# A change to a kernel

A Trainium2 kernel in raw Bass. Each change is traced through the code before it is run; then its result is given, and at the end why.

## The inputs

From the reference program:

~~~python
kernel_name = 'mk_adaln_ffn_d2_seqx_r4_058f0b'
~~~

The reference program's inputs, by name, type and shape:

~~~text
x: float32 [32, 64, 1024]
itok_B_0_7: int32 [32]
itok_B_78_3631: int32 [32]
L0_cond_W: float32 [1024, 1024]
L0_cond_Wr: float32 [8, 1024]
L0_cond_A: float32 [8, 16, 1024]
L0_cond_B: float32 [8, 1024, 16]
L0_ffn_Wq: float32 [64, 1024]
L0_ffn_Wr: float32 [48, 64]
L0_ffn_aux_keys: float32 [256, 64]
L0_ffn_aux_values: float32 [256, 1024]
L0_ffn_Wvd: float32 [64, 1024]
L0_ffn_Wvu: float32 [1024, 64]
L0_ffn_Wu1: float32 [256, 1024]
L0_ffn_bu1: float32 [256]
L0_ffn_Wu2: float32 [1, 256]
L0_ffn_bu2: float32 [1]
L0_ffn_gate_w1: float32 []
L0_ffn_gate_bias: float32 []
L0_ffn_log_rel: float32 [256]
L1_cond_log_dt: float32 [64]
L1_cond_C: float32 [64, 64, 2]
L1_cond_log_A_real: float32 [64, 64]
L1_cond_A_imag: float32 [64, 64]
L1_cond_D: float32 [64]
L1_ffn_c1_w: float32 [16, 1024]
L1_ffn_c2_w: float32 [3584, 16]
L1_ffn_w1: float32 [3584, 1024]
L1_ffn_w2t: float32 [3584, 1024]
~~~

## The kernel

This version passes the check below. Parts that the changes do not touch are left out, as marked.

~~~python
from contextlib import ExitStack
import numpy as np
import concourse.bass as bass
from concourse import mybir
F32 = mybir.dt.float32
F16 = mybir.dt.float16
I32 = mybir.dt.int32
ALU = mybir.AluOpType
ACT = mybir.ActivationFunctionType
AX_X = mybir.AxisListType.X
P = 128
B, H, L = 32, 64, 1024
TOK = B * H
KT = L // P
GT = 512
NG = TOK // GT
TPG = GT // P
BPT = P // H
HPG = H // NG
NE, RK = 8, 16
BOT, RD, NS = 64, 48, 256
UH = 256
SN = 64
TA, TB = 32, 32
# ... lines 25 to 30 left out
PAIR = 2 * P
STEP = 2
NT = TOK // P
SPC = NT // STEP
ST = STEP * P
# ... lines 36 to 39 left out
S_W = 64.0
S_R = 16.0
TWO_PI = 6.283185
LN2_HI, LN2_LO = 0.693359375, -2.12194440e-4
MAGIC = 12582912.0
# ... lines 45 to 50 stand in the diff
    c[:, C_TA:C_TA + TA] = TB * np.arange(TA)[::-1]
    c[:, C_POS:C_POS + KT] = np.arange(KT)[None] * P + np.arange(P)[::-1, None]
    c[:, C_EXP:C_EXP + NE] = np.arange(NE)
    c[:SN, C_PHA] = 0.25
    c[SN:, C_PHB] = 0.25
    c[:SN, C_SGN] = 1.0
    c[SN:, C_SGN] = -1.0
    c[:, C_ONE] = 1.0
    c[64, C_E64] = 1.0
    c[:, C_ID:] = np.eye(P)
    return c
class Arena:
    def __init__(self, region, words):
        self.region, self.words, self.at = region, words, 0
    def take(self, shape, dt=F32, parts=P):
        n = int(np.prod(shape))
        words = n if dt != F16 else (n + 1) // 2
        words = (words + 7) // 8 * 8
        ap = self.region[0:parts, self.at:self.at + words]
        if dt != F32:
            ap = ap.bitcast(dt)
        ap = ap[:, 0:n]
        self.at += words
        assert self.at <= self.words, (self.at, self.words)
        if len(shape) == 2:
            ap = ap.rearrange("p (a b) -> p a b", a=shape[0])
# ... lines 77 to 84 stand in the diff
        OUT = ctx.enter_context(nc.sbuf_tensor("OUT", [P, KT, TOK], F32))
        XF = ctx.enter_context(nc.sbuf_tensor("XF", [P, KT * TOK], F32))
        WORDS = 20440
        AR = ctx.enter_context(nc.sbuf_tensor("AR", [P, WORDS], F32))
        PS = ctx.enter_context(nc.psum_tensor("PS", [P, 8, 512], F32))
        PSH = PS[:, :, :].bitcast(F16)
        kp = [nc.dram_tensor(n, (H, KROWS), F16).ap() for n in ("taps_hi", "taps_lo")]
        xr = Arena(XF, KT * TOK)
        Wsp = [xr.take([KT, L], F16) for _ in range(2)]
        xsp = [xr.take([KT, GT], F16) for _ in range(2)]
        hsp = [xr.take([KT, GT], F16) for _ in range(2)]
        assert xr.at == KT * TOK
# ... lines 97 to 103 stand in the diff
        z_at = a.at - 2 * L
        z_all = AR[:, z_at:z_at + TOK]
# ... lines 106 to 115 left out
        ones = sq[:, 0:P]
# ... lines 117 to 123 left out
        MK = a.take([2 * NS])
        AV = a.take([2, 2 * BOT])
        SA = a.take([2 * NS])
# ... lines 127 to 134 stand in the diff
        seall = a.take([TOK // P])
        nm = a.take([2])
        v8 = a.take([8])
# ... lines 138 to 146 stand in the diff
        c = Arena(AR, WORDS)
        c.at = u1_at
        wvu32 = c.take([L])
# ... lines 150 to 159 stand in the diff
        w2r = [f.take([RING, L], F16) for _ in range(2)]
        m_at = f.at
# ... lines 162 to 173 left out
        f2.at = w2_at
        toep = [[f2.take([L], F16) for _ in range(2)] for _ in range(4)]
        c1s = [f2.take([KT, C1R], F16) for _ in range(2)]
        id32 = f2.take([P])
        len_i = f2.take([B], I32)
        len_f = f2.take([B])
        posF = f2.take([KT])
        nkf = f2.take([2, NT])
        f2.at = m_at
        y32 = f2.take([2, KT * 2 * B])
        f2.at = mk_at
        ymask = f2.take([KT, 2 * B])
        s_x = sem("x_loaded")
        s_xp = [sem(f"x_piece{i}_loaded") for i in range(KT // 2)]
        s_stage = [sem(f"stage{i}_loaded") for i in range(4)]
# ... lines 189 to 194 stand in the diff
        s_prev = sem("prep_evacuated")
        s_lg = sem("logits_ready")
# ... lines 197 to 206 left out
        s_hev = sem("h0_in_sbuf")
# ... lines 208 to 210 left out
        s_sq = sem("h0_squares_summed")
# ... lines 212 to 218 left out
        s_e = sem("attention_exp_done")
        s_st = sem("token_sums_ready")
        s_str = sem("token_sums_read")
# ... lines 222 to 228 left out
        s_kst = sem("taps_stored")
# ... lines 230 to 234 left out
        s_var = sem("variance_ready")
        s_lv = sem("log_variance_ready")
        s_lvs = sem("log_variance_sums_ready")
# ... lines 238 to 246 left out
        s_eT = sem("attention_turned")
# ... lines 248 to 258 left out
        s_x1 = sem("x1_ready")
        s_uh = sem("x1_hi_made")
        s_ul = sem("x1_lo_made")
        s_lenl = sem("lengths_loaded")
# ... lines 263 to 265 left out
        s_y = sem("y_masked")
# ... lines 267 to 272 left out
        s_a1h = sem("rank_hi_made")
        s_a1l = sem("rank_lo_made")
# ... lines 275 to 280 left out
        s_m = sem("hidden_masked")
        s_mh = sem("hidden_hi_made")
# ... lines 283 to 289 stand in the diff
            (Asp[0], Asp[1], AT.rearrange("(k p) e -> p k e", p=P), [KT, P], S_W),
        ]
        wt = WT.rearrange("(k p) o -> k p o", p=P)
# ... lines 293 to 297 left out
        u1v = Wu1T.rearrange("(k p) e -> p k e", p=P)
        pieces += [(U1[0][:, 4 * i:4 * i + 4, :], U1[1][:, 4 * i:4 * i + 4, :], u1v[:, 4 * i:4 * i + 4, :], [4, UH], 1.0)
                   for i in range(2)]
# ... lines 301 to 307 stand in the diff
        def staged(n, shape):
            s = stage[n % 4][:, 0:int(np.prod(shape))]
            return s.rearrange("p (a b) -> p a b", a=shape[0]) if len(shape) == 2 else s
        def head_of(x, h, n):
            v = x.rearrange("p k (b h) -> p k h b", h=H)
# ... lines 313 to 339 stand in the diff
        def w2_source(it, half):
            return w2[bass.ds(it * P, P), half * 512:half * 512 + 512]
# ... lines 342 to 347 left out
        def chunk_pieces(s, phase, last=False):
# ... lines 349 to 374 left out
        KST_FIRST, KST_GROUP = 32, 32 * HPG
        def tap_rows(i, g, hh):
            src = kp[i][bass.ds(g * HPG + hh, 1), 0:L]
            return bass.AP(tensor=src.tensor, offset=src.offset, ap=[[TB, TA], [1, TB]])
        block = ctx.enter_context(nc.Block())
        @block.sync
        def _(sp):
# ... lines 382 to 390 stand in the diff
                sp.dma_start(staged(n, shape), src).then_inc(s_stage[n % 4], 16)
            sp.wait_ge(s_pz, 2)
            for i in range(2):
                sp.dma_start(kp[i][:, L:KROWS], zpad[0:H, :]).then_inc(s_kst, 16)
            sp.wait_ge(s_pre, 3)
            sp.wait_ge(s_prev, PREV)
            with sp.Fori(0, NG - 1) as g:
                sp.wait_ge(s_xh, XP + g)
                sp.dma_start(OUT[:, :, tok(g + 1)], xv[:, :, tok(g + 1)]).then_inc(s_x, 16)
                sp.wait_ge(s_kc, START + 2 * g + 2)
                for i in range(2):
                    for hh in range(HPG):
                        sp.dma_start(tap_rows(i, g, hh), ksp[i][:, hh, :]).then_inc(s_kst, 16)
            sp.wait_ge(s_kc, START + 2 * NG)
            for i in range(2):
                for hh in range(HPG):
                    sp.dma_start(tap_rows(i, NG - 1, hh), ksp[i][:, hh, :]).then_inc(s_kst, 16)
            sp.wait_ge(s_u, 2 * NG)
            for i in range(2):
# ... lines 410 to 417 stand in the diff
                    src = kp[j][bass.ds(h, 1), 0:L]
                    src = bass.AP(tensor=src.tensor, offset=src.offset, ap=[[1, P], [1, L]])
                    sp.dma_start(toep[i][j], src).then_inc(s_tp[i], 16)
            def piece(n, par, dst, src, first=False):
                if not first:
                    sp.wait_ge(s_fhi, n - 1)
                    sp.wait_ge(s_flo, n - 1)
                sp.dma_start(dst, src).then_inc(s_fst[par], 16)
# ... lines 426 to 436 left out
            def w1_piece(q, par):
                src = w1L[0:1, 0:P, 0:512]
                at = (q // 2) * (P * KT * PAIR) + (2 * (q % 2) + par) * 512
                src = bass.AP(tensor=src.tensor, offset=src.offset + at, ap=[[KT * PAIR, P], [1, 512]])
# ... lines 441 to 463 left out
            for j in range(SPC):
                w = 4 if j < SPC - 1 else 2
                for o in range(0, KT, w):
                    sp.wait_ge(s_oa, START + OP * (SPC * (NC - 1) + j) + (o + w) // 2)
                    sp.dma_start(ov[:, o:o + w, j * ST:j * ST + ST], OUT[:, o:o + w, j * ST:j * ST + ST]).then_inc(s_out, 16)
                    stores += 1
            sp.wait_ge(s_out, 16 * stores)
        @block.tensor
        def _(pe):
            def mm3(dst, lhs, rhs, k, n, more=False):
                (lh, ll), (rh, rl) = lhs, rhs
                pe.matmul(dst, lh, rh, start=(k == 0), stop=False)
# ... lines 476 to 501 stand in the diff
                mm.then_inc(s_z, 1)
            def group(g, is_first=False):
                def x_split(k):
                    if is_first and k % 2 == 0:
                        pe.wait_ge(s_xh, k // 2 + 1)
                        pe.wait_ge(s_xl, k // 2 + 1)
# ... lines 508 to 511 left out
                def lora(o):
                    dst = PS[:, h_bank(o, is_first), :]
# ... lines 514 to 517 left out
                def logits():
                    for t in range(TPG):
                        for k in range(KT):
                            mm = mm3(PS[:, 0, NE * t:NE * t + NE], [x[:, k, t * P:t * P + P] for x in xsp],
                                     [w[:, k, :] for w in Rsp], k, KT)
                    mm.then_inc(s_lg, 1)
                def down(ks=range(KT)):
                    for k in ks:
                        mm = mm3(PS[:, 1, :], [w[:, k, :] for w in Asp], [x[:, k, :] for x in xsp], k, KT)
                    if k == KT - 1:
                        mm.then_inc(s_ha, 1)
                def turn_gates():
                    pe.wait_ge(s_gx, g + 1)
                    for t in range(TPG):
                        mm = pe.transpose(PS[:, 4, t * P:t * P + P], Gx[:, t * P:t * P + P], ident)
                    mm.then_inc(s_gT, 1)
                if is_first:
                    pe.wait_ge(s_shi, N_A)
                    pe.wait_ge(s_slo, N_A)
# ... lines 537 to 548 stand in the diff
                    pe.wait_ge(s_hgh, g + 1)
                    pe.wait_ge(s_hgl, g + 1)
# ... lines 551 to 560 stand in the diff
                    logits()
                    pe.wait_ge(s_scr, START + TPG * g)
                    down()
                    for o in range(KT):
                        pe.wait_ge(s_hev, START + KT * g + o - 1)
# ... lines 566 to 572 left out
                            lora(0)
                        lora(o)
# ... lines 575 to 581 stand in the diff
                    pe.wait_ge(s_hh, KT * g + k + 1)
                    pe.wait_ge(s_hl, KT * g + k + 1)
                    mm = mm3(PS[0:BOT + 1, 5, :], [w[:, k, :] for w in Qsp], [x[:, k, :] for x in hsp], k, KT)
                mm.then_inc(s_q, 1)
                for n in range(2):
                    for k in range(KT):
                        mm = mm3(PS[:, 6 + n, :], [w[:, k, n * P:n * P + P] for w in U1], [x[:, k, :] for x in hsp], k, KT)
                    mm.then_inc(s_u, 1)
                pe.wait_ge(s_qT, g + 1)
                def scores(t):
                    pe.wait_ge(s_scr, START + TPG * g + t - 1)
# ... lines 593 to 597 left out
                for h in range(HPG):
                    mm = pe.matmul(PS[0:TA, 5, h * TB:h * TB + TB], ph[1][:, h, :], ph[0][:, h, :], start=True, stop=True)
# ... lines 600 to 602 left out
                for t in range(TPG):
# ... lines 604 to 607 left out
                    mm = pe.matmul(PS[:, 6, 8 + t:9 + t], gl[:, 1, c], wu2s[:, 1:2], start=False, stop=True)
                mm.then_inc(s_st, 1)
                scores(2)
                scores(3)
            group(0, is_first=True)
            with pe.Fori(1, NG - 1) as g:
                group(g)
# ... lines 615 to 621 stand in the diff
                pe.wait_ge(s_dg, g + 1)
                pe.matmul(PS[:, g, :], ones, diag[g].rearrange("p t c -> p (t c)"), start=True, stop=True).then_inc(s_gb, 1)
            pe.wait_ge(s_wh, 1)
            pe.wait_ge(s_wl, 1)
            with pe.Fori(0, NG) as g:
# ... lines 627 to 636 stand in the diff
            pe.wait_ge(s_ulp, 3 * KT * NG // 4)
            with pe.Fori(0, H // 8) as q:
# ... lines 639 to 645 stand in the diff
                        dst = bank[:, d:KT, i % 2, :]
                        th, tl = [t[:, (KT - 1 - d) * P:(KT - d) * P] for t in toep[i % 4]]
# ... lines 648 to 650 left out
                        mm = pe.matmul(dst, tl, uh, start=False, stop=(d == KT - 1))
                    mm.then_inc(s_cv, 1)
            pe.wait_ge(s_fhi, N_C1)
            pe.wait_ge(s_flo, N_C1)
            pe.wait_ge(s_yh, START + H // 2)
            pe.wait_ge(s_yl, START + H // 2)
            with pe.Fori(0, NG // 2) as g2:
                for j in range(2):
                    pe.wait_ge(s_a1l, START + 2 * g2)
                    for k in range(KT):
                        mm = mm3(PS[0:C1R, 4 + j, :], [w[:, k, :] for w in c1s],
# ... lines 662 to 665 left out
            def inter(n, s, j, t):
                if not first(n):
                    pe.wait_ge(s_mk, STEP * n + t - 1)
                T = STEP * j + t
                pe.matmul(PS[:, t, :], a1s[:, T * P:T * P + P], c2s[:, bass.ds(s * CI * P, CI * P)],
                          start=True, stop=True).then_inc(s_in, 1)
            def hidden(n, phase, j, t):
                if not first(n):
                    pe.wait_ge(s_m, STEP * n + t - 1)
                T, (a_, b_) = STEP * j + t, W1_SLOTS[phase]
                dst = PS[:, 2 + t, :]
                def operands(k):
                    if isinstance(k, int):
                        y = [x[:, k, T * P:T * P + P] for x in fsp]
                        return y, [w[:, a_:b_ + 1:b_ - a_, k, :] for w in w1r]
                    y = [x[:, bass.ds(k, 1), T * P:T * P + P].rearrange("p a b -> p (a b)") for x in fsp]
                    return y, [w[:, a_:b_ + 1:b_ - a_, bass.ds(k, 1), :].rearrange("p s a b -> p s (a b)") for w in w1r]
                (yh, yl), (wh, wl) = operands(0)
                pe.matmul(dst, yh, wh, start=True, stop=False)
                pe.matmul(dst, yh, wl, start=False, stop=False)
                with pe.Fori(1, tiles[T]) as k:
                    (kh, kl), (vh, vl) = operands(k)
                    pe.matmul(dst, kh, vh, start=False, stop=False)
                    pe.matmul(dst, kh, vl, start=False, stop=False)
                    pe.matmul(dst, kl, vh, start=False, stop=False)
                pe.matmul(dst, yl, wh, start=False, stop=True).then_inc(s_g1, 1)
            def turn(n, t):
                pe.wait_ge(s_mh, STEP * n + t + 1)
                pe.wait_ge(s_ml, STEP * n + t + 1)
                if not first(n):
                    pe.wait_ge(s_mTs, STEP * n + t - 1)
                for part in range(2):
                    for i in range(CI):
# ... lines 699 to 712 stand in the diff
                for j in range(SPC):
                    n = SPC * s + j
# ... lines 715 to 720 left out
                    pe.wait_ge(s_mTs, STEP * n + STEP)
                    for o in range(KT):
# ... lines 723 to 727 left out
                        dst = PS[:, 6 + o // 2 % 2, (o % 2) * ST:(o % 2) * ST + ST]
                        for k in range(CI):
                            r = (CI * phase + k) % RING
                            mm = mm3(dst, [w[:, r, o * P:o * P + P] for w in w2r], [msp[j % 2][:, part, k, :] for part in range(2)],
# ... lines 732 to 743 left out
                    chunk(s + j, j)
            chunk(NC - 1, (NC - 1) % BODY, last=True)
# ... lines 746 to 778 stand in the diff
                               PS[:, 6, :].rearrange("p (t n c) -> p n t c", t=2, n=2), ACT.Copy).then_inc(s_eTs, 1)
            def reading(g):
                act.wait_ge(s_z, g + 1)
                act.activation(z_all[:, bass.ds(g * GT, GT)], PS[:, 5, :], ACT.Copy).then_inc(s_zc, 1)
            def group(g, is_first=False, last=False):
# ... lines 784 to 786 left out
                act.activation(gTs, PS[:, 4, :], ACT.Copy).then_inc(s_gTs, 1)
                act.wait_ge(s_hg, g + 1)
                act.activation(hgsp[0], hg32, ACT.Copy).then_inc(s_hgh, 1)
                for o in range(KT):
                    act.wait_ge(s_base, KT * g + o + 1)
                    act.wait_ge(s_oadd, START + KT * g + o - 1)
                    act.wait_ge(s_sq, START + 2 * (KT * g + o - 1))
# ... lines 794 to 812 stand in the diff
                act.wait_ge(s_q, g + 1)
                act.activation(qT[0:BOT + 1, :], PS[0:BOT + 1, 5, :], ACT.Copy).then_inc(s_qT, 1)
                for n in range(2):
                    act.wait_ge(s_u, 2 * g + n + 1)
                    act.activation(gl[:, n, :], PS[:, 6 + n, :], ACT.Gelu_apprx_tanh, bias=bu1s[:, n:n + 1]).then_inc(s_gl, 1)
                for t in range(TPG):
                    act.wait_ge(s_t, TPG * g + t + 1)
# ... lines 820 to 825 stand in the diff
            group(NG - 1, last=True)
            for half in range(2):
                turned_memory(NG - 1, half)
# ... lines 829 to 837 stand in the diff
                act.wait_ge(s_zg, g + 1)
                act.activation(zsp[:, bass.ds(g, 1), :].rearrange("p a t -> p (a t)"), z_all[:, bass.ds(g * GT, GT)],
                               ACT.Copy).then_inc(s_zh, 1)
            for g in range(NG):
                high_memory(g)
            with act.Fori(0, NG) as g:
                for o in range(KT):
                    act.wait_ge(s_x1, START + KT * g + o + 1)
                    act.activation(fsp[0][:, o, tok(g)], OUT[:, o, tok(g)], ACT.Copy).then_inc(s_uh, 1)
            act.wait_ge(s_lenl, 48)
# ... lines 848 to 870 left out
            def first_w2(j):
                tile, half = w2_first[j]
# ... lines 873 to 897 left out
            def chunk(s, phase, last=False):
                what = chunk_pieces(s, phase, last)
                def pieces_of(js):
                    for j in js:
# ... lines 902 to 911 left out
                        ring, _, at = what[j]
# ... lines 913 to 931 left out
        def _(dve):
            done = [0]
            def step(ins):
                ins.then_inc(s_dve, 1)
                done[0] += 1
                dve.wait_ge(s_dve, done[0])
            dve.memset(zpad, 0.0).then_inc(s_pz, 1)
            dve.memset(Dall, 0.0).then_inc(s_pz, 1)
            def lo_piece(n):
                hi, lo, _, shape, scale = pieces[n]
                dve.wait_ge(s_shi, n + 1)
# ... lines 943 to 953 stand in the diff
            done[0] = 1
            dve.wait_ge(s_small, 16 * NSM)
# ... lines 956 to 960 left out
            dve.reciprocal(t_[0], t_[0]).then_inc(s_dsm, 1)
# ... lines 962 to 965 left out
            def wide(ap, n):
                return ap.unsqueeze(2).broadcast_to([P, TPG, n])
# ... lines 968 to 973 stand in the diff
                step(dve.scalar_tensor_tensor(out=Lg, in0=PS[:, 0, 0:TPG * NE].rearrange("p (t e) -> p t e", t=TPG),
                                              scalar=1.0 / S_R, in1=b5[:, TPG * g:TPG * g + TPG, :], op0=ALU.mult, op1=ALU.add))
# ... lines 976 to 1007 left out
                if not last:
                    dve.wait_ge(s_xh, XP + g + 1)
                    dve.tensor_tensor(xsp[1], OUT[:, :, tok(g + 1)], xsp[0], ALU.subtract).then_inc(s_xl, 1)
                for t in range(TPG):
                    dve.wait_ge(s_sc, TPG * g + t + 1)
                    dve.tensor_tensor(SA.rearrange("p (a n) -> p a n", a=2), PS[:, 1 + 3 * (t % 2), :].rearrange("p (a n) -> p a n", a=2),
                                      lrel.unsqueeze(1).broadcast_to([P, 2, NS]), ALU.add).then_inc(s_scr, 1)
                    dve.wait_ge(s_scr, START + TPG * g + t + 1)
                    step(dve.max(v8, SA[:, 0:NS]))
                    dve.wait_ge(s_e, START + TPG * g + t)
                    step(dve.match_replace(tm, v8, SA[:, 0:NS], -3.0e38))
# ... lines 1019 to 1027 stand in the diff
                step(dve.scalar_tensor_tensor(out=kf[:, :, TB - 1], in0=Dall[:, bass.ds(g * HPG, HPG)], scalar=S_W,
                                              in1=kf[:, :, TB - 1], op0=ALU.mult, op1=ALU.add))
                dve.tensor_copy(ksp[0], kf).then_inc(s_kc, 1)
                dve.wait_ge(s_kc, START + 2 * g + 1)
# ... lines 1032 to 1046 stand in the diff
            step(dve.tensor_scalar(gate[:, 5, :], gate[:, 2, :], gate[:, 3, 2:3], 0.5, ALU.mult, ALU.mult))
            step(dve.scalar_tensor_tensor(out=gate[:, 5, :], in0=gate[:, 4, :], scalar=2.5, in1=gate[:, 5, :], op0=ALU.mult, op1=ALU.add))
            step(dve.tensor_scalar(gate[:, 5, :], gate[:, 5, :], 0.0, 5.0, ALU.max, ALU.min))
            step(dve.tensor_scalar(gate[:, 6, :], gate[:, 5, :], -0.5, 1.0 / 1.5, ALU.add, ALU.mult))
            dve.tensor_scalar(gate[:, 6, :], gate[:, 6, :], 0.0, 1.0, ALU.max, ALU.min).then_inc(s_un, 1)
# ... lines 1052 to 1054 left out
            dve.wait_ge(s_e, START + NG * TPG)
# ... lines 1056 to 1062 left out
            dve.scalar_tensor_tensor(out=wvu[1][0:BOT, :], in0=wvu32[0:BOT, :], scalar=S_W, in1=wvu[0][0:BOT, :], op0=ALU.mult,
                                     op1=ALU.subtract).then_inc(s_wl, 1)
            for g in range(NG):
# ... lines 1066 to 1070 left out
                dve.wait_ge(s_zg, g + 1)
                dve.tensor_tensor(zsp[BOT:2 * BOT, g, :], z[BOT:2 * BOT, :], zsp[BOT:2 * BOT, g, :], ALU.subtract).then_inc(s_zl, 1)
# ... lines 1073 to 1083 stand in the diff
            for k in range(KT):
                for c in range(2):
# ... lines 1086 to 1131 left out
            def first_w2(j):
                tile, half = w2_first[j]
# ... lines 1134 to 1173 left out
            def chunk(s, phase, last=False):
                what = chunk_pieces(s, phase, last)
                def pieces_of(js):
                    for j in js:
                        if j < len(what):
                            ring, _, at = what[j]
# ... lines 1180 to 1212 left out
        def _(pool):
            done = [0]
            def step(ins):
                ins.then_inc(s_pool, 1)
                done[0] += 1
                pool.wait_ge(s_pool, done[0])
# ... lines 1219 to 1222 left out
            def fraction(out_, a_, tmp):
                ts(tmp, a_, MAGIC, -MAGIC, ALU.add, ALU.add)
                tt(out_, a_, tmp, ALU.subtract)
# ... lines 1226 to 1232 stand in the diff
            ts(r2, k2, -LN2_HI, 0.0, ALU.mult, ALU.add)
            tt(r2, logs, r2, ALU.add)
# ... lines 1235 to 1326 left out
def kernel(**inputs):
# ... lines 1328 to 1333 left out
    bands2 = np.zeros((C1R, INTER), np.float32)
    for i in range(3):
# ... lines 1336 to 1341 stand in the diff
        "WrT": v["L0_cond_Wr"].T,
        "AT": v["L0_cond_A"].reshape(NE * RK, L).T,
# ... lines 1344 to 1347 left out
        "keysT": v["L0_ffn_aux_keys"].T,
        "valuesT": v["L0_ffn_aux_values"].T,
# ... lines 1350 to 1365 stand in the diff
        "w1L": turned(v["L1_ffn_w1"]).reshape(IT // 2, PAIR, KT, P).transpose(0, 3, 2, 1).reshape(IT // 2, P, KT * PAIR),
# ... lines 1367 to 1373 stand in the diff
    for name, a in arrays.items():
        a = np.ascontiguousarray(a)
# ... lines 1376 to 1381 left out
~~~

## The check

Each version is built for the chip and then run in the instruction-level simulator with its race detector on. The run must end, and the outputs must be finite and agree with the reference within bounds. A version can fail by a data race, a semaphore race, a deadlock, NaN or inf, wrong values, a read of memory that it has not written, or a refusal by the build. The simulator fills memory that was never written with NaN and refuses most reads of bytes that still belong to an earlier tile. The race detector takes semaphore waits and drains, with what follows from them, as order. Queue order serves between TensorE's matmuls and transposes, except in the row-tile case below; on another engine it does not order a compute instruction's write after an earlier compute instruction's read, whatever the distance. It also counts as data races, when nothing orders them, two engines on one PSUM bank and 32-partition quadrant, reads included; two matmuls from different row tiles of one tiling mode into one bank and quadrant; and two Pool instructions in which different Q7 cores both read or both write the same 16 partitions, the cores being counted from each operand's start partition. A wait on an engine's compute instruction covers its earlier compute instructions. Most reads of SBUF or PSUM bytes last written under another tensor's name are refused, padding included.

## Change 1, to the kernel above

~~~diff
--- before.py
+++ after.py
@@ -45,6 +45,11 @@
 BIG = 1.0e30
 C_TB, C_TA, C_POS, C_EXP, C_PHA, C_PHB, C_SGN, C_ONE, C_E64, C_ID = 0, 32, 64, 72, 80, 81, 82, 83, 84, 85
 C_N = C_ID + P
+K_REL = C_N
+K_SCAL = K_REL + NS
+K_BU1, K_WU2 = K_SCAL + 3, K_SCAL + 5
+K_MODE = K_WU2 + 2
+K_N = K_MODE + 5 * H
 def shape_constants():
     c = np.zeros((P, C_N), np.float32)
     c[:, C_TB:C_TB + TB] = np.arange(TB)[::-1]
@@ -77,8 +82,8 @@
         elif len(shape) == 3:
             ap = ap.rearrange("p (a b c) -> p a b c", a=shape[0], b=shape[1])
         return ap
-def build(nc, xT, WT, WrT, AT, BT, WqT, Wr, Wr2T, keysT, valuesT, WvdT, WvuT, Wu1T, bu1, Wu2, bu2, gate_w1,
-          gate_bias, log_rel, log_dt, Cri, lar, aim, Dh, c1P, c2T, w1L, w2, ids, lens, consts, out):
+def build(nc, xT, WT, WrT, AT, BT, WqT, Wr, Wr2T, keysT, valuesT, WvdT, WvuT, Wu1T, packed, Dh, c1P, c2T, w1L, w2, ids,
+          lens, out):
     with ExitStack() as ctx:
         def sem(name):
             return ctx.enter_context(nc.semaphore(name))
@@ -97,7 +102,9 @@
         xr = Arena(XF, KT * TOK)
         fsp = [xr.take([KT, TOK], F16) for _ in range(2)]
         a = Arena(AR, WORDS)
-        cst = a.take([C_N])
+        cst = a.take([K_N])
+        lrel = cst[:, K_REL:K_REL + NS]
+        scal, bu1s, wu2s = cst[:, K_SCAL:K_SCAL + 3], cst[:, K_BU1:K_BU1 + 2], cst[:, K_WU2:K_WU2 + 2]
         stage = [a.take([L]) for _ in range(4)]
         e_g = stage[0].rearrange("p (t n) -> p t n", t=TPG)
         eT = stage[1].rearrange("p (n t) -> p n t", n=2)
@@ -127,8 +134,7 @@
         tm = a.take([NS])
         ph = [a.take([HPG, TB]) for _ in range(3)]
         mg = [a.take([HPG, TB]) for _ in range(2)]
-        lrel = a.take([NS])
-        small = a.take([20, SN])
+        small = a.take([15, H])
         gts = a.take([7, TPG * NE])
         gs = a.take([6, TPG])
         st = a.take([3, TOK // P])
@@ -138,9 +144,6 @@
         gate = a.take([12, NT])
         b5 = gate[:, 0:NE, :].rearrange("p a b -> p (a b)").rearrange("p (t e) -> p t e", t=NT)
         zpad = gate[:, NE:12, :].rearrange("p a b -> p (a b)").bitcast(F16)
-        scal = a.take([8])
-        bu1s = a.take([2])
-        wu2s = a.take([2])
         ids_i = tm[:, 0:TOK // P].bitcast(I32)
         ids_f = tm[:, TOK // P:2 * TOK // P]
         Dall = a.take([H], F32, TA)
@@ -150,10 +153,12 @@
         wvu = [c.take([L], F16) for _ in range(2)]
         ident = cst[:, C_ID:C_ID + P]
         diag = [x.rearrange("p (t c) -> p t c", t=TPG) for x in (gl[:, 0, :], gl[:, 1, :], MK, SA)]
-        logs, exps = small[:, 0:2, :], small[:, 2:4, :]
+        modes = cst[:, K_MODE:K_N].rearrange("p (a h) -> p a h", a=5)
+        logs, exps = modes[:, 0:2, :], small[:, 0:2, :]
         dt_s, are_s = exps[:, 0, :], exps[:, 1, :]
-        aim_s, cr_s, ci_s, R_s, th_s, s1_s, s2_s = (small[:, i, :] for i in range(4, 11))
-        t_ = [small[:, 11 + i, :] for i in range(9)]
+        aim_s, cr_s, ci_s = (modes[:, i, :] for i in range(2, 5))
+        R_s, th_s, s1_s, s2_s = (small[:, i, :] for i in range(2, 6))
+        t_ = [small[:, 6 + i, :] for i in range(9)]
         f = Arena(AR, WORDS)
         w1r = [f.take([RING // 2, KT, PAIR], F16) for _ in range(2)]
         w2_at = f.at
@@ -189,6 +194,7 @@
         s_shi = sem("stage_hi_made")
         s_slo = sem("stage_lo_made")
         s_small = sem("small_loaded")
+        s_fold = sem("folded_operands_loaded")
         s_xh = sem("x_hi_made")
         s_xl = sem("x_lo_made")
         s_pre = sem("prep_product")
@@ -283,7 +289,7 @@
         s_ml = sem("hidden_lo_made")
         s_o = sem("ffn_out_ready")
         s_oa = sem("ffn_out_added")
-        START = 2
+        START = 4
         from_start = [s_str, s_scr, s_hev, s_kc, s_gl, s_oadd, s_sq, s_x1, s_y, s_yh, s_yl, s_a1l, s_oa, s_o, s_e]
         pieces = [
             (Rsp[0], Rsp[1], WrT.rearrange("(k p) e -> p k e", p=P), [KT, NE], S_R),
@@ -301,7 +307,7 @@
         NPC = len(pieces)
         N_A = 2
         XP = KT // 2
-        BANK0 = [2, 3, 5, 6, 7, 2, 3, 5]
+        BANK0 = [2, 3, 5, 6, 7, 2, 3, 2]
         WIDE = 5
         def h_bank(o, is_first):
             return BANK0[o] if is_first else 2 + o % 2
@@ -313,27 +319,19 @@
             return v[:, :, bass.ds(h, n), :] if n > 1 else v[:, :, bass.ds(h, 1), :].rearrange("p k c b -> p k (c b)")
         def tok(g):
             return bass.ds(g * GT, GT)
-        small_loads = [
-            (cst, consts), (bu1s, bu1), (wu2s, Wu2),
-            (scal[:, 0:1], bu2.partition_broadcast(P)), (scal[:, 1:2], gate_w1.partition_broadcast(P)),
-            (scal[:, 2:3], gate_bias.partition_broadcast(P)),
-            (lrel, log_rel.partition_broadcast(P)),
-        ]
         idv = ids.rearrange("(t c) -> c t", c=BPT)
+        small_loads = [(cst, packed), (Dall[TA - 1:TA, :], Dh)]
         small_loads += [(ids_i[H * i:H * i + H, :], idv[i].partition_broadcast(H)) for i in range(BPT)]
-        for half in range(2):
-            r = slice(SN * half, SN * half + SN)
-            small_loads += [(logs[r, 1, :], lar), (aim_s[r, :], aim), (cr_s[r, :], Cri[0]), (ci_s[r, :], Cri[1])]
-        small_loads += [(logs[:, 0, :], log_dt.partition_broadcast(P)), (Dall[TA - 1:TA, :], Dh)]
         vT = OUT[:, :, (NG - 1) * GT:(NG - 1) * GT + NS]
         spare = OUT[:, :, NG * GT - NS:NG * GT]
         fold_keys, fold_rk = spare[0:BOT, 0, :], spare[0:RD, 1, :]
         fold_wr, fold_wr2 = spare[0:RD, 2, 0:BOT], spare[0:BOT, 3, 0:RD]
         vdT = [spare[:, 4 + k // 4, BOT * (k % 4):BOT * (k % 4) + BOT] for k in range(KT)]
+        NSM = len(small_loads)
         small_loads += [(fold_wr, Wr), (fold_wr2, Wr2T), (fold_keys, keysT), (vT, valuesT.rearrange("(k p) n -> p k n", p=P))]
         small_loads += [(spare[:, 4 + i, :].rearrange("p (k e) -> p k e", k=4),
                          WvdT.rearrange("(k p) e -> p k e", p=P)[:, 4 * i:4 * i + 4, :]) for i in range(2)]
-        NSM = len(small_loads)
+        NSF = len(small_loads)
         w1v = w1L.rearrange("t p c -> (t p) c")
         def w1_source(pair, q):
             return w1v[bass.ds(pair * P, P), q * 512:q * 512 + 512]
@@ -382,9 +380,9 @@
             xv = xT.rearrange("(k p) t -> p k t", p=P)
             ov = out.rearrange("(k p) t -> p k t", p=P)
             for n, (hi, lo, src, shape, _) in enumerate(pieces):
-                if N_A <= n < N_A + KT and n % 2 == 0:
-                    k = n - N_A
-                    sp.dma_start(OUT[:, k:k + 2, 0:GT], xv[:, k:k + 2, 0:GT]).then_inc(s_xp[k // 2], 16)
+                if n == N_A:
+                    for k in range(0, KT, 2):
+                        sp.dma_start(OUT[:, k:k + 2, 0:GT], xv[:, k:k + 2, 0:GT]).then_inc(s_xp[k // 2], 16)
                 if n >= 4:
                     sp.wait_ge(s_shi, n - 3)
                     sp.wait_ge(s_slo, n - 3)
@@ -410,8 +408,8 @@
                 sp.dma_start(wvu32[BOT * i:BOT * i + BOT, :], WvuT).then_inc(s_wvu, 16)
             sp.wait_ge(s_aux, KT * NG)
             sp.dma_start(len_i, lens.partition_broadcast(P)).then_inc(s_lenl, 16)
-            sp.dma_start(posF, consts[:, C_POS:C_POS + KT], allow_slow_non_contiguous=True).then_inc(s_lenl, 16)
-            sp.dma_start(id32, consts[:, C_ID:C_ID + P]).then_inc(s_lenl, 16)
+            sp.dma_start(posF, packed[:, C_POS:C_POS + KT], allow_slow_non_contiguous=True).then_inc(s_lenl, 16)
+            sp.dma_start(id32, packed[:, C_ID:C_ID + P], allow_slow_non_contiguous=True).then_inc(s_lenl, 16)
             sp.wait_ge(s_kst, 32 + 32 * HPG * NG)
             def toeplitz(h, i):
                 for j in range(2):
@@ -476,26 +474,28 @@
                 pe.matmul(dst, lh, rl, start=False, stop=False)
                 return pe.matmul(dst, ll, rh, start=False, stop=(k == n - 1 and not more))
             def fold():
-                pe.wait_ge(s_small, 16 * NSM)
+                pe.wait_ge(s_fold, 16 * (NSF - NSM))
                 pe.matmul(PS[0:RD, 4, 0:NS], fold_wr2, fold_keys, start=True, stop=True).then_inc(s_pre, 1)
                 for n in range(2):
                     for k in range(KT):
-                        mm = pe.matmul(PS[:, 1, BOT * n:BOT * n + BOT], vT[:, k, n * P:n * P + P], vdT[k],
+                        mm = pe.matmul(PS[:, 4, NS + BOT * n:NS + BOT * n + BOT], vT[:, k, n * P:n * P + P], vdT[k],
                                        start=(k == 0), stop=(k == KT - 1))
                 mm.then_inc(s_pre, 1)
-                pe.wait_ge(s_prev, 1)
+            def fold_router():
+                pe.wait_ge(s_prev, 4)
                 pe.matmul(PS[0:BOT, 4, 0:NS], fold_wr, fold_rk, start=True, stop=True).then_inc(s_pre, 1)
                 pe.wait_ge(s_prev, PREV)
-            def read_memory(g):
-                for t in range(TPG):
-                    pe.wait_ge(s_e, START + TPG * g + t + 1)
-                    if t == 2:
+            def read_memory(g, part):
+                if part < 2:
+                    pe.wait_ge(s_e, START + TPG * g + 2 * part + 2)
+                    if part:
                         pe.wait_ge(s_eTs, 2 * g + 1)
-                    for n in range(2):
-                        at = ((t % 2) * 2 + n) * P
-                        mm = pe.transpose(PS[:, 6, at:at + P], e_g[:, t, n * P:n * P + P], ident)
-                    if t % 2:
-                        mm.then_inc(s_eT, 1)
+                    for t in range(2 * part, 2 * part + 2):
+                        for n in range(2):
+                            at = ((t % 2) * 2 + n) * P
+                            mm = pe.transpose(PS[:, 6, at:at + P], e_g[:, t, n * P:n * P + P], ident)
+                    mm.then_inc(s_eT, 1)
+                    return
                 pe.wait_ge(s_eTs, 2 * g + 2)
                 for n in range(2):
                     mm = pe.matmul(PS[:, 5, :], AV[:, n, :], eT[:, n, :], start=(n == 0), stop=(n == 1))
@@ -537,12 +537,15 @@
                     for k in range(KT):
                         x_split(k)
                         down([k])
-                        if k == KT - 1:
-                            logits()
+                    logits()
+                    for k in range(KT):
                         pe.wait_ge(s_shi, N_A + k + 1)
                         pe.wait_ge(s_slo, N_A + k + 1)
                         for o in range(WIDE):
                             base(o, [k])
+                        if k == 2:
+                            fold()
+                    fold_router()
                     pe.wait_ge(s_shi, NPC)
                     pe.wait_ge(s_slo, NPC)
                     turn_gates()
@@ -551,10 +554,9 @@
                     for o in range(WIDE):
                         lora(o)
                     for o in range(WIDE, KT):
-                        pe.wait_ge(s_hev, START + o - WIDE + 1)
+                        pe.wait_ge(s_hev, START + max(i for i in range(o) if BANK0[i] == BANK0[o]) + 1)
                         base(o)
                         lora(o)
-                    fold()
                 else:
                     pe.wait_ge(s_xh, XP + g)
                     pe.wait_ge(s_xl, XP + g)
@@ -575,7 +577,8 @@
                         if o == 2:
                             pe.wait_ge(s_str, START + g)
                             pe.wait_ge(s_kc, START + 2 * g)
-                            read_memory(g - 1)
+                        if 2 <= o < 5:
+                            read_memory(g - 1, o - 2)
                 pe.wait_ge(s_one, 1)
                 pe.wait_ge(s_zc, g)
                 for k in range(KT):
@@ -615,7 +618,8 @@
             group(NG - 1)
             pe.wait_ge(s_str, START + NG)
             pe.wait_ge(s_kc, START + 2 * NG)
-            read_memory(NG - 1)
+            for part in range(3):
+                read_memory(NG - 1, part)
             pe.wait_ge(s_lvs, 1)
             pe.matmul(PS[:, 7, 0:1], ones, gate[:, 3, 0:1], start=True, stop=True).then_inc(s_gsum, 1)
             for g in range(NG):
@@ -627,10 +631,10 @@
                 pe.wait_ge(s_zh, g + 1)
                 pe.wait_ge(s_zl, g + 1)
                 for o in range(KT):
-                    pe.wait_ge(s_x1, START + KT * g + o - 1)
+                    pe.wait_ge(s_x1, START + KT * g + o - 3)
                     z = zsp[:, bass.ds(g, 1), :].rearrange("p a t -> p (a t)")
-                    pe.matmul(PS[:, 6 + o % 2, :], wvu[0][:, o * P:o * P + P], z, start=True, stop=False)
-                    pe.matmul(PS[:, 6 + o % 2, :], wvu[1][0:BOT, o * P:o * P + P], z[0:BOT, :], start=False, stop=True)\
+                    pe.matmul(PS[:, 4 + o % 4, :], wvu[0][:, o * P:o * P + P], z, start=True, stop=False)
+                    pe.matmul(PS[:, 4 + o % 4, :], wvu[1][0:BOT, o * P:o * P + P], z[0:BOT, :], start=False, stop=True)\
                       .then_inc(s_aux, 1)
             pe.wait_ge(s_uh, KT * NG)
             pe.wait_ge(s_ul, KT * NG // 4)
@@ -639,7 +643,7 @@
                 for i in range(8):
                     pair = i // 2
                     if i % 2 == 0:
-                        pe.wait_ge(s_y, START + 4 * q)
+                        pe.wait_ge(s_y, START + 4 * q + pair - 3)
                     pe.wait_ge(s_tp[i % 4], 32 * (2 * q + i // 4 + 1))
                     bank = PS[:, pair, :].rearrange("p (i c b) -> p i c b", i=KT, c=2)
                     for d in range(KT):
@@ -699,14 +703,14 @@
                         at = (part * CI + i) * P
                         mm = pe.transpose(PSH[:, 4 + t, at:at + P], mtok[t][:, part, i * P:i * P + P], idF)
                 mm.then_inc(s_mT, 1)
-            pe.wait_ge(s_a1h, NG)
-            pe.wait_ge(s_a1l, START + NG)
             pe.wait_ge(s_fhi, N_C2)
             pe.wait_ge(s_flo, N_C2)
             for t in range(STEP):
+                hidden(0, 0, 0, t)
+            pe.wait_ge(s_a1h, NG)
+            pe.wait_ge(s_a1l, START + NG)
+            for t in range(STEP):
                 inter(0, 0, 0, t)
-            for t in range(STEP):
-                hidden(0, 0, 0, t)
             for t in range(STEP):
                 turn(0, t)
             def chunk(s, phase, last=False):
@@ -746,33 +750,36 @@
         @block.scalar
         def _(act):
             act.wait_ge(s_pz, 2)
-            for dst, src in small_loads:
+            for dst, src in small_loads[:NSM]:
                 act.dma_start(dst, src, allow_slow_non_contiguous=True).then_inc(s_small, 16)
+            for dst, src in small_loads[NSM:]:
+                act.dma_start(dst, src, allow_slow_non_contiguous=True).then_inc(s_fold, 16)
             def hi_piece(n):
                 hi, _, _, shape, scale = pieces[n]
                 act.wait_ge(s_stage[n % 4], 16 * (n // 4 + 1))
                 act.activation(hi, staged(n, shape), ACT.Copy, scale=scale).then_inc(s_shi, 1)
+            def folded():
+                act.wait_ge(s_pre, 2)
+                act.activation(fold_rk, PS[0:RD, 4, 0:NS], ACT.Copy).then_inc(s_prev, 1)
+                act.activation(MK[0:BOT, NS:2 * NS], fold_keys, ACT.Copy, scale=BOT ** -0.5).then_inc(s_prev, 1)
+                for i in range(2):
+                    act.activation(AV[:, :, BOT * i:BOT * i + BOT], PS[:, 4, NS:NS + 2 * BOT].rearrange("p (n c) -> p n c", n=2),
+                                   ACT.Copy).then_inc(s_prev, 1)
             hi_piece(0)
             hi_piece(1)
             for n in range(N_A, NPC):
-                if n < N_A + KT and n % 2 == 0:
-                    k = n - N_A
-                    act.wait_ge(s_xp[k // 2], 16)
-                    act.activation(xsp[0][:, k:k + 2, :], OUT[:, k:k + 2, 0:GT], ACT.Copy).then_inc(s_xh, 1)
+                if n == N_A:
+                    for k in range(0, KT, 2):
+                        act.wait_ge(s_xp[k // 2], 16)
+                        act.activation(xsp[0][:, k:k + 2, :], OUT[:, k:k + 2, 0:GT], ACT.Copy).then_inc(s_xh, 1)
                 hi_piece(n)
+                if n == N_A + KT - 2:
+                    folded()
             act.wait_ge(s_pool, POOL_HALF)
             act.activation(t_[1], t_[1], ACT.Sin, scale=TWO_PI).then_inc(s_rexp, 1)
             act.activation(t_[2], t_[2], ACT.Sin, scale=TWO_PI / 2).then_inc(s_rexp, 1)
-            def folded():
-                act.wait_ge(s_pre, 1)
-                act.activation(fold_rk, PS[0:RD, 4, 0:NS], ACT.Copy).then_inc(s_prev, 1)
-                act.activation(MK[0:BOT, NS:2 * NS], fold_keys, ACT.Copy, scale=BOT ** -0.5).then_inc(s_prev, 1)
-                act.wait_ge(s_pre, 2)
-                for i in range(2):
-                    act.activation(AV[:, :, BOT * i:BOT * i + BOT], PS[:, 1, 0:2 * BOT].rearrange("p (n c) -> p n c", n=2),
-                                   ACT.Copy).then_inc(s_prev, 1)
-                act.wait_ge(s_pre, 3)
-                act.activation(MK[0:BOT, 0:NS], PS[0:BOT, 4, 0:NS], ACT.Copy, scale=RD ** -0.5).then_inc(s_prev, 1)
+            act.wait_ge(s_pre, 3)
+            act.activation(MK[0:BOT, 0:NS], PS[0:BOT, 4, 0:NS], ACT.Copy, scale=RD ** -0.5).then_inc(s_prev, 1)
             def turned_memory(g, half):
                 act.wait_ge(s_eT, 2 * g + half + 1)
                 act.activation(eT[:, :, half * 2 * P:half * 2 * P + 2 * P].rearrange("p n (t c) -> p n t c", t=2),
@@ -794,19 +801,16 @@
                     act.activation(h32[:, o % 2, :], PS[:, h_bank(o, is_first), :], ACT.Copy, scale=1.0 / S_W).then_inc(s_hev, 1)
                     act.wait_ge(s_hev, START + KT * g + o + 1)
                     act.activation(hsp[0][:, o, :], h32[:, o % 2, :], ACT.Copy).then_inc(s_hh, 1)
-                    if not is_first and o in (1, 2, 3):
-                        if o < 3:
-                            turned_memory(g - 1, o - 1)
-                        else:
-                            reading(g - 1)
+                    if not is_first and o in (2, 3):
+                        turned_memory(g - 1, o - 2)
+                    if not is_first and o == 5:
+                        reading(g - 1)
                     if o == 4:
                         act.wait_ge(s_ph, g + 1)
                         for i in range(3):
                             act.activation(ph[i], ph[i], ACT.Sin, scale=TWO_PI).then_inc(s_phd, 1)
                         for i in range(2):
                             act.activation(mg[i], mg[i], ACT.Exp).then_inc(s_phd, 1)
-                if is_first:
-                    folded()
                 if not last:
                     act.wait_ge(s_x, 16 * g + 16)
                     act.activation(xsp[0], OUT[:, :, tok(g + 1)], ACT.Copy).then_inc(s_xh, 1)
@@ -820,6 +824,10 @@
                     at = bass.ds(TPG * g + t, 1)
                     act.activation(e_g[:, t, :], tm, ACT.Exp, bias=nm[:, t % 2:t % 2 + 1],
                                    accum_out=seall[:, at]).then_inc(s_e, 1)
+                    if t == 1 and last:
+                        act.wait_ge(s_var, 1)
+                        act.activation(gate[:, 2, :], gate[:, 1, :], ACT.Ln, bias=1.0).then_inc(s_lv, 1)
+                        act.activation(gate[:, 4, :], st[:, 2, :], ACT.Sigmoid, bias=scal[:, 0:1]).then_inc(s_lv, 1)
             group(0, is_first=True)
             with act.Fori(1, NG - 1) as g:
                 group(g)
@@ -829,9 +837,6 @@
             reading(NG - 1)
             act.wait_ge(s_wvu, 32)
             act.activation(wvu[0], wvu32, ACT.Copy, scale=S_W).then_inc(s_wh, 1)
-            act.wait_ge(s_var, 1)
-            act.activation(gate[:, 2, :], gate[:, 1, :], ACT.Ln, bias=1.0).then_inc(s_lv, 1)
-            act.activation(gate[:, 4, :], st[:, 2, :], ACT.Sigmoid, bias=scal[:, 0:1]).then_inc(s_lv, 1)
             act.wait_ge(s_un, 1)
             act.activation(gate[:, 7, :], gate[:, 6, :], ACT.Sigmoid, bias=scal[:, 2:3], scale=scal[:, 1:2]).then_inc(s_sg, 1)
             def high_memory(g):
@@ -943,11 +948,11 @@
                 dve.scalar_tensor_tensor(out=lo, in0=staged(n, shape), scalar=scale, in1=hi, op0=ALU.mult,
                                          op1=ALU.subtract).then_inc(s_slo, 1)
             for n in range(N_A + KT):
-                if n >= N_A and n % 2 == 0:
-                    k = n - N_A
-                    dve.wait_ge(s_xh, k // 2 + 1)
-                    dve.tensor_tensor(xsp[1][:, k:k + 2, :], OUT[:, k:k + 2, 0:GT], xsp[0][:, k:k + 2, :], ALU.subtract)\
-                       .then_inc(s_xl, 1)
+                if n == N_A:
+                    for k in range(0, KT, 2):
+                        dve.wait_ge(s_xh, k // 2 + 1)
+                        dve.tensor_tensor(xsp[1][:, k:k + 2, :], OUT[:, k:k + 2, 0:GT], xsp[0][:, k:k + 2, :], ALU.subtract)\
+                           .then_inc(s_xl, 1)
                 lo_piece(n)
             dve.memset(Qsp[0][:, :, BOT:BOT + 1], 1.0).then_inc(s_dve, 1)
             dve.memset(Qsp[1][:, :, BOT:BOT + 1], 0.0).then_inc(s_one, 1)
@@ -968,6 +973,19 @@
             def row(ap):
                 return ap.unsqueeze(1).broadcast_to([P, TPG, NE])
             iota = cst[:, C_EXP:C_EXP + NE]
+            def token_sums(g):
+                dve.wait_ge(s_st, g + 1)
+                dve.tensor_copy(st[:, :, bass.ds(TPG * g, TPG)], PS[:, 6, 0:3 * TPG].rearrange("p (a t) -> p a t", a=3))\
+                   .then_inc(s_str, 1)
+            def variances():
+                dve.wait_ge(s_str, START + NG)
+                dve.wait_ge(s_sq, START + 2 * KT * NG)
+                dve.wait_ge(s_kst, KST_FIRST)
+                step(dve.memset(ones, 1.0))
+                step(dve.tensor_scalar(gate[:, 0, :], st[:, 0, :], 1.0 / L, None, ALU.mult))
+                step(dve.tensor_tensor(gate[:, 1, :], gate[:, 0, :], gate[:, 0, :], ALU.mult))
+                dve.scalar_tensor_tensor(out=gate[:, 1, :], in0=st[:, 1, :], scalar=1.0 / L, in1=gate[:, 1, :], op0=ALU.mult,
+                                         op1=ALU.subtract).then_inc(s_var, 1)
             def group(g, last=False):
                 dve.wait_ge(s_lg, g + 1)
                 Lg = t8(0)
@@ -1019,9 +1037,13 @@
                     step(dve.tensor_tensor(tm, tm, SA[:, 0:NS], ALU.is_equal))
                     step(dve.scalar_tensor_tensor(out=tm, in0=tm, scalar=-BIG, in1=SA[:, NS:2 * NS], op0=ALU.mult, op1=ALU.add))
                     dve.tensor_reduce(nm[:, t % 2:t % 2 + 1], tm, AX_X, ALU.max, negate=True).then_inc(s_t, 1)
-                dve.wait_ge(s_st, g + 1)
-                dve.tensor_copy(st[:, :, bass.ds(TPG * g, TPG)], PS[:, 6, 0:3 * TPG].rearrange("p (a t) -> p a t", a=3))\
-                   .then_inc(s_str, 1)
+                    if t == 1:
+                        token_sums(g)
+                        if last:
+                            variances()
+                    if t == 2 and last:
+                        dve.wait_ge(s_lv, 2)
+                        dve.tensor_reduce(gate[:, 3, 0:1], gate[:, 2, :], AX_X, ALU.add).then_inc(s_lvs, 1)
                 dve.wait_ge(s_k, g + 1)
                 dve.wait_ge(s_kst, KST_FIRST + g * KST_GROUP)
                 step(dve.tensor_scalar(kf, PS[0:TA, 5, :].rearrange("p (h b) -> p h b", h=HPG), 2.0 * S_W, None, ALU.mult))
@@ -1032,15 +1054,6 @@
                 dve.tensor_tensor(ksp[1], kf, ksp[0], ALU.subtract).then_inc(s_kc, 1)
             for g in range(NG):
                 group(g, last=(g == NG - 1))
-            dve.wait_ge(s_str, START + NG)
-            dve.wait_ge(s_sq, START + 2 * KT * NG)
-            step(dve.memset(ones, 1.0))
-            step(dve.tensor_scalar(gate[:, 0, :], st[:, 0, :], 1.0 / L, None, ALU.mult))
-            step(dve.tensor_tensor(gate[:, 1, :], gate[:, 0, :], gate[:, 0, :], ALU.mult))
-            dve.scalar_tensor_tensor(out=gate[:, 1, :], in0=st[:, 1, :], scalar=1.0 / L, in1=gate[:, 1, :], op0=ALU.mult,
-                                     op1=ALU.subtract).then_inc(s_var, 1)
-            dve.wait_ge(s_lv, 2)
-            dve.tensor_reduce(gate[:, 3, 0:1], gate[:, 2, :], AX_X, ALU.add).then_inc(s_lvs, 1)
             dve.wait_ge(s_gsum, 1)
             step(dve.tensor_scalar(gate[:, 3, 1:2], PS[:, 7, 0:1], 1.0 / TOK, 1e-6, ALU.mult, ALU.add))
             step(dve.reciprocal(gate[:, 3, 2:3], gate[:, 3, 1:2]))
@@ -1073,11 +1086,12 @@
             with dve.Fori(0, NG) as g:
                 for o in range(KT):
                     dve.wait_ge(s_aux, KT * g + o + 1)
-                    dve.scalar_tensor_tensor(out=OUT[:, o, tok(g)], in0=PS[:, 6 + o % 2, :], scalar=1.0 / S_W, in1=OUT[:, o, tok(g)],
+                    dve.scalar_tensor_tensor(out=OUT[:, o, tok(g)], in0=PS[:, 4 + o % 4, :], scalar=1.0 / S_W, in1=OUT[:, o, tok(g)],
                                              op0=ALU.mult, op1=ALU.add).then_inc(s_x1, 1)
-                    if o % 4 == 0:
-                        dve.wait_ge(s_uh, KT * g + o + 1)
-                        dve.tensor_tensor(fsp[1][:, o, tok(g)], OUT[:, o, tok(g)], fsp[0][:, o, tok(g)], ALU.subtract)\
+                    if o % 4 == 2:
+                        k = o - 2
+                        dve.wait_ge(s_uh, KT * g + k + 1)
+                        dve.tensor_tensor(fsp[1][:, k, tok(g)], OUT[:, k, tok(g)], fsp[0][:, k, tok(g)], ALU.subtract)\
                            .then_inc(s_ul, 1)
             dve.wait_ge(s_lenf, 1)
             dve.wait_ge(s_aux, KT * NG)
@@ -1226,7 +1240,7 @@
             for one in from_start:
                 pool.sem_inc(one, START)
             pool.wait_ge(s_small, 16 * NSM)
-            k2, r2, p2, e2 = (small[:, 11 + 2 * i:13 + 2 * i, :] for i in range(4))
+            k2, r2, p2, e2 = (small[:, 6 + 2 * i:8 + 2 * i, :] for i in range(4))
             ts(logs, logs, -87.0, 88.0, ALU.max, ALU.min)
             ts(k2, logs, float(np.log2(np.e)), MAGIC, ALU.mult, ALU.add)
             ts(k2, k2, -MAGIC, 0.0, ALU.add, ALU.add)
@@ -1336,6 +1350,14 @@
         bands[:, RB * i:RB * i + RANK] = turned(v["L1_ffn_c1_w"]).T
         bands2[RB * i:RB * i + RANK] = v["L1_ffn_c2_w"].T
     Cm = v["L1_cond_C"]
+    def rows(x):
+        return np.broadcast_to(np.asarray(x).reshape(1, -1), (P, np.asarray(x).size))
+    modes = [v["L1_cond_log_A_real"].T, v["L1_cond_A_imag"].T, Cm[:, :, 0].T, Cm[:, :, 1].T]
+    packed = np.concatenate(
+        [shape_constants(), rows(v["L0_ffn_log_rel"]), rows(v["L0_ffn_bu2"]), rows(v["L0_ffn_gate_w1"]),
+         rows(v["L0_ffn_gate_bias"]), v["L0_ffn_bu1"].reshape(2, P).T, v["L0_ffn_Wu2"].reshape(2, P).T,
+         rows(v["L1_cond_log_dt"])] + [np.concatenate([m, m], axis=0) for m in modes], axis=1)
+    assert packed.shape == (P, K_N)
     arrays = {
         "xT": v["x"].transpose(2, 0, 1).reshape(L, TOK),
         "WT": v["L0_cond_W"].T,
@@ -1350,16 +1372,7 @@
         "WvdT": v["L0_ffn_Wvd"].T,
         "WvuT": v["L0_ffn_Wvu"].T,
         "Wu1T": v["L0_ffn_Wu1"].T,
-        "bu1": v["L0_ffn_bu1"].reshape(2, P).T,
-        "Wu2": v["L0_ffn_Wu2"].reshape(2, P).T,
-        "bu2": v["L0_ffn_bu2"].reshape(1),
-        "gate_w1": v["L0_ffn_gate_w1"].reshape(1),
-        "gate_bias": v["L0_ffn_gate_bias"].reshape(1),
-        "log_rel": v["L0_ffn_log_rel"],
-        "log_dt": v["L1_cond_log_dt"],
-        "Cri": Cm.transpose(2, 1, 0),
-        "lar": v["L1_cond_log_A_real"].T,
-        "aim": v["L1_cond_A_imag"].T,
+        "packed": packed,
         "Dh": v["L1_cond_D"].reshape(1, H),
         "c1P": bands,
         "c2T": bands2,
@@ -1367,7 +1380,6 @@
         "w2": v["L1_ffn_w2t"],
         "ids": v["itok_B_0_7"],
         "lens": v["itok_B_78_3631"],
-        "consts": shape_constants(),
     }
     nc = _bacc.Bacc("TRN2", target_bir_lowering=False, num_devices=1)
     given, args = {}, []
~~~

### Trace

1. Hunks in order.
- K_* constants: one packed row of K_N = 796 words.
- build signature, `cst`, `lrel`, `scal`, `bu1s`, `wu2s`: now slices of `cst`. `small` goes from 20 to 15 rows and `modes` is a view of `cst`.
- `s_fold` is new; START goes 2 to 4; BANK0[7] goes 5 to 2.
- `small_loads` is split at NSM and NSF.
- The x loads, x splits and `lo_piece`/`hi_piece` order are regrouped at n == N_A.
- `posF` and `id32` load from `packed`.
- `fold` moves to bank 4, after k == 2; `fold_router` is new; `read_memory` has three parts; logits come before the bases.
- Aux products use banks 4 to 7; the conv wait on `s_y` is loosened; `hidden` precedes `inter`.
- ACT: `folded` inside the piece loop, `reading` at o == 5, Ln and Sigmoid at t == 1 of the last group.
- DVE: `token_sums` and `variances` at t == 1, lvs at t == 2, fsp lo at o%4 == 2.
- Host: the packed array.

2. Packing. C_N = 85+128 = 213, K_REL = 213, K_SCAL = 469, K_BU1 = 472, K_WU2 = 474, K_MODE = 476, K_N = 796. The host concatenates 213+256+1+1+1+2+2+64+4·64 = 796, in that order. `modes` 0 is log_dt, 1 log_A_real, 2 aim, 3 and 4 the two parts of C, each stacked twice over 128 rows. `logs` takes 0:2 and `aim_s, cr_s, ci_s` take 2 to 4, which agrees. `small`: exps 0:2, four at 2 to 5, `t_` at 6 to 14; `k2…e2` at 6 to 13. Old offsets 11+2i alias `t_` the same way. Pool code at 1235 to 1326 is left out.

3. Space: `cst` 216 to 800 words (+584), lrel -256, small -320, three small buffers -24: 16 words less in all. Could the later overlay from offset 0 (`w1r`) hit `scal`, now at word 469? `scal` is last read by the `s_sg` activation. The SP loads for the FFN shown come after `sp.wait_ge(s_aux, KT * NG)`, and aux needs gated memory, hence `s_sg`. The first weight-load lines are left out.

4. Who waits for `cst`? NSM = 4: cst, Dall, two ids, all on `s_small`. PE dropped its `s_small` wait in `fold`. Its first use of `ident` is `turn_gates`, after `s_gx` from DVE, which did `dve.wait_ge(s_small, 16 * NSM)`. ACT's `bu1s` use follows POOL_HALF, while Pool waits `s_small` first. `wu2s` on PE comes later still.

5. `s_fold` counts 6 DMAs, all awaited in full before `fold`. ACT reads `fold_keys` only after `s_pre` 2, which PE raises after that wait.

6. Does fold in bank 4 collide? PE writes columns 0:256, then 256:320 and 320:384, one closed group after another, so `first_mm` clearing the bank's bits destroys no open sum. Bases use banks 2, 3, 5, 6, 7. ACT's four reads raise `s_prev` to 4; `fold_router` waits 4 before rewriting bank 4. ACT's fifth read raises PREV (old count 1+1+2+1 = 5, new 4+1 = 5), and PE waits it before `turn_gates` writes bank 4.

7. Deadlock at startup? `folded` sits after hi_piece(8); hi 8 needs its stage load, which waits shi 5 and slo 5. PE reaches `fold` with shi 5, slo 5, and DVE gives slo 5 from lo_piece(4). ACT then gets `s_pre` 2 and goes on to 9. PE's k = 7 needs 10 hi and 10 lo; DVE makes exactly 10 in that loop. PE then waits PREV, which needs all hi pieces and POOL_HALF. PE formerly waited shi/slo NPC here, so all pieces can finish with PE stopped. Pool cannot read PSUM, and ACT passed POOL_HALF before any `gTs`, so POOL_HALF likely depends on nothing of PE that is not already issued. No cycle.

8. x order: ACT makes four `s_xh` before hi_piece(2), DVE four `s_xl`; SP loads all four x pieces at n == 2. PE's `down` then logits need only those and pieces 0 and 1.

9. BANK0[7] = 2. o = 5 waits START+1, o = 6 START+2, o = 7 `max(0, 5)+1` = START+6. ACT's o = 5 needs base and lora 5, already issued. The q product into bank 5 is behind START+6, so o = 2's read is over. In group 1, o = 0 writes bank 2 after START+8-1 = START+7, one short of o = 7's read. Yet PE already passed `s_hh` 8 in the q loop, and ACT's hh 8 follows hev START+8. Covered.

10. `read_memory` parts, g = 1. o = 2: `s_str` START+1 and `s_kc` START+2, then part 0 into bank 6, eT 1. ACT at o = 2 copies, eTs 1. o = 3: part 1 waits eTs 1, gives eT 2; ACT o = 3 copies. o = 4: part 2 waits eTs 2 and writes bank 5. ACT reads it at o = 5, needing base(5), which waits only hev for o ≤ 3. q waits `s_zc` 1. For g = 3 all values shift by 4. eT is rewritten only after ACT's earlier wait on `s_z`, and e_g only after eT 2.

11. DVE `token_sums` at t == 1: PE raises `s_st` before `scores(2)`, so DVE already had to outlast it for t = 2; no new cycle. Bank 6 is read while scores use banks 1 and 4. In the last group `variances` needs `s_str`, `s_sq` in full, then `s_var`; ACT waits `s_var` after exp t = 1, whose inputs DVE had issued. Exp t = 2 follows DVE t = 2, which needs exp t = 1 only. `s_lv` 2 is then reached. Gate rows 0 to 4 overlay `b5`, whose last read lies behind several `step` waits. `ones` overlays `sq`, guarded by `s_sq`.

12. Aux banks 4 to 7: o waits START+8g+o-3; the earlier use is o-4, whose x1 is number 8g+o-3. Exact. g = 0, o = 0 waits 1, met by Pool's START; START = 4 keeps this positive. Old contents: bank 4 scores read before `s_e`, bank 5 by kf (`s_kc`) and `s_zc`, bank 6 by eTs, bank 7 by `s_gsum`'s reader before gating.

13. fsp lo: o = 2 and 6 handle k = 0 and 4, behind `s_uh` 8g+k+1; count 2 per group, 8 in all, as PE waits.

14. Conv: bank `pair` of trip q waits 4(q-1)+pair+1 = 4q+pair-3 masked outputs. q = 0, pair 0 waits START-3 = 1; q = 7, pair 3 waits START+28. Exact, if `s_y` rises once per pair, as the old 4q implies.

15. `hidden` first: banks 2 and 3, last read for y before `s_yh` START+32. Its weights sit behind N_C2, which still precedes it with the same counts; inputs fsp were already used by c1. `inter` keeps both a1 waits. Neither uses the other's bank.

16. No fault was found on the printed lines. The riskiest new access is group 1's write to bank 2 after BANK0[7] = 2, closed by `pe.wait_ge(s_hh, KT * g + k + 1)`. The remaining doubt lies in left-out Pool and weight-load lines. The forecast is that it passes.

Verdict before the run: it passes the check (chance of passing: 82 in 100).

### Result

The version passed the check.

## Why change 1 passed

A near version failed with a data race:

~~~text
PsumBankConflict: PSUM bank conflict (core 0): Activation READ(PS) and the earlier PE WRITE(PS) both use PSUM bank 5, partitions 0-31, and nothing orders them: the earlier instruction is PE instruction #378 and engine Activation is only synchronized with PE instructions through #358.
Prior Instruction I-1578 :  PE Matmult out=[dt.float32@PS_set+2560:[[4096, 65], [1, 512]]] in=[dt.float16@XF_set+31744:[[32768, 128], [1, 512]], dt.float16@AR_set+18374:[[40880, 128], [1, 65]]] start_tensor_calc=False stop_tensor_calc=False tile_size=(128, 128) tile_position=(0, 0) 
[cut]
~~~

From that version to this one:

~~~diff
--- before.py
+++ after.py
@@ -308,5 +308,5 @@
         N_A = 2
         XP = KT // 2
-        BANK0 = [2, 3, 5, 6, 7, 2, 3, 5]
+        BANK0 = [2, 3, 5, 6, 7, 2, 3, 2]
         WIDE = 5
         def h_bank(o, is_first):
@@ -555,5 +555,5 @@
                         lora(o)
                     for o in range(WIDE, KT):
-                        pe.wait_ge(s_hev, START + o - WIDE + 1)
+                        pe.wait_ge(s_hev, START + max(i for i in range(o) if BANK0[i] == BANK0[o]) + 1)
                         base(o)
                         lora(o)
~~~

The easiest place to break was bank 5 in the first group. In the kernel before the change, `BANK0[7]` was 5, and `fold()` after the output loop ended in `pe.wait_ge(s_prev, PREV)`. ACT ran `folded()` only after its own output loop, so that wait held the q product back until ACT had read output 7. The change moves the fold forward, and that accidental order is lost.

The near version kept output 7 in bank 5. The q loop waits only `s_hh` and `s_hl` for its own k, so k = 0 to 6 may write bank 5 before ACT reads output 7. The message fits: PE offset 2560 is 5 · 512, 65 columns is `BOT + 1`, and XF offset 31744 is `hsp[1]`, k = 6. Counting back three matmuls per k, #358 is just before the q product and #378 is its k = 6 low part. The Activation read is output 7's copy to `h32`: output 2's read was awaited at START + 3 before output 7 was written, and the `qT` read waits `s_q`.

In this version outputs 0, 5 and 7 use bank 2. Output 7 waits START + 6, past output 5's read. That also covers output 2, now the only output of the first group in bank 5. The PSUM page's rule decides: two engines must not be on one bank and quadrant unordered.

The trace in hindsight. Step 9 decided it: bank 5's last reader is output 2, behind START + 6, and group 1's write to bank 2 follows `s_hh` 8. It did not say that the old fold's PREV wait had protected bank 5.

Step 10 is false in "For g = 3 all values shift by 4": against g = 1, `s_kc`, `s_eT` and `s_eTs` values shift by 4, but `s_str` goes from START+1 to START+3 and `s_zc` from 1 to 3, a shift of 2. The order still holds. Two smaller slips change nothing: in step 2 only `modes` 1 to 4 are stacked twice, while log_dt is broadcast by `rows`; in step 6 only three of ACT's four activations read bank 4, and the other reads `fold_keys` in SBUF.

Step 7's claim on POOL_HALF, step 6's PREV of 5 and step 14's one `s_y` per pair rest on left-out lines. The pass settles these doubts for the simulator only; no chip run is shown.

To carry over. When a block that ends in a wait is moved earlier, list every PSUM bank rewritten after its old place, and find for each the wait that now covers its last reader.
